# A change to a kernel

A Trainium2 kernel in raw Bass. Each change is traced through the code before it is run; then its result is given, and at the end why.

## The inputs

The reference program's inputs, by name, type and shape:

~~~text
x: float32 [4, 512, 512]
cond_2048: float32 [4, 512]
L0_attn_wq: float32 [512, 512]
L0_attn_wk: float32 [128, 512]
L0_attn_wv: float32 [128, 512]
L0_attn_wo: float32 [512, 512]
L0_cond2_W_ih: float32 [512, 1536]
L0_cond2_W_hh: float32 [512, 1536]
L0_cond2_b_ih: float32 [1536]
L0_cond2_b_hh: float32 [1536]
L0_ffn_gate_w: float32 [16, 512]
L0_ffn_w1: bfloat16 [16, 352, 512]
L0_ffn_w2: bfloat16 [16, 512, 352]
L0_ffn_w3: bfloat16 [16, 352, 512]
L0_ffn_sw1: bfloat16 [704, 512]
L0_ffn_sw2: bfloat16 [512, 704]
L0_ffn_sw3: bfloat16 [704, 512]
~~~

## The kernel

This version passes the check below. Parts that the changes do not touch are left out, as marked.

~~~python
from contextlib import ExitStack
import concourse.bass as bass
from concourse import mybir
P = 128
B, S, D = 4, 512, 512
NKV, G, HD = 8, 4, 16
E, TOPI, SI = 16, 352, 704
KT = D // P
ST = S // P
QT = NKV * G // 4
M3 = 3 * D // P
TB = 64
NBLK = S // TB
TOK = B * TB
ROWS = E * TOPI + SI
NCH = -(-ROWS // P)
PAIRS = TB // 2
SHARED, LOW = 32, 64
HALF = 2.0 ** 15
QS = 2.0 ** -4
CREDIT = 1
COLS, HALFC = 32, 16
ALU = mybir.AluOpType
ACT = mybir.ActivationFunctionType
AX = mybir.AxisListType
F32 = mybir.dt.float32
F16 = mybir.dt.float16
BF16 = mybir.dt.bfloat16
def build(nc, a):
    with ExitStack() as ctx:
        def keep(name, shape, dt):
            return ctx.enter_context(nc.sbuf_tensor(name, shape, dt))
        ps = ctx.enter_context(nc.psum_tensor("ps", [P, 8, 512], F32))
        x2T = keep("x2T", [P, KT, B, S], F32)
        whh = keep("whh", [P, 2, KT, 3 * D], F16)
        bias = keep("bias", [P, 2, M3], F32)
        gi_dram = nc.dram_tensor("gi_scratch", (NBLK, P, M3, B, TB), F32, kind="Internal").ap()
        nc.disable_value_cache = True
        attention(nc, a, ps, x2T, whh, bias, gi_dram)
        scan_and_ffn(nc, a, ps, x2T, whh, bias, gi_dram)
def attention(nc, a, ps, x2T, whh, bias, gi_dram):
    with ExitStack() as ctx:
        def sb(name, shape, dt):
            return ctx.enter_context(nc.sbuf_tensor(name, shape, dt))
        def sem(name):
            return ctx.enter_context(nc.semaphore(name))
        stage = sb("stage", [P, M3 * D], F32)
        wih = sb("wih", [P, 2, M3, KT, P], F16)
        sgq = sb("sgq", [P, KT, QT, P], F16)
        sgk = sb("sgk", [P, KT, 2, P], F16)
        sgv = sb("sgv", [P, KT, P], F16)
        sgo = sb("sgo", [P, QT, D], F16)
        sums = sb("sums", [P, 4], F32)
        wsc = sb("wsc", [P, 4], F32)
        cs = sb("cs", [P, 2], F32)
        ones = sb("ones", [P, P], F32)
        negI = sb("negI", [P, P], F16)
        mask = sb("mask", [P, 2, P], F16)
        sel = sb("sel", [P, 32, P], F16)
        cst = sb("cst", [P, 8], F32)
        xT = sb("xT", [P, KT, S], F32)
        grid = sb("grid", [P, D], F32)
        dist = sb("dist", [P, KT, D], F32)
        pairs = sb("pairs", [P, 2, 2, KT, S], F16)
        pairW, pairU = pairs[:, 0], pairs[:, 1]
        pairO = pairs[:].rearrange("p a s k t -> p (a s k t)").rearrange("p (s k t) -> p s k t", s=2, k=QT)
        pairX = sb("pairX", [P, 2, KT, S], F16)
        kq = sb("kq", [P, 2, 2, S], F16)
        qd = sb("qd", [P, 2, S], F16)
        qq = sb("qq", [P, QT, S], F16)
        va = sb("va", [P, ST, NKV, 2 * HD], F32)
        mx = sb("mx", [P, ST, QT * 4], F32)
        nm = sb("nm", [P, ST, QT * 4], F16)
        nmT = sb("nmT", [P, S], F16)
        ident = sb("ident", [P, P], F16)
        prob = sb("prob", [P, 3, 2, S], F32)
        den, rec, on = dist[:, 0], dist[:, 1], dist[:, 2:4]
        gis = stage
        w_in, w_cast, w_sign, w_free = sem("w_in"), sem("w_cast"), sem("w_sign"), sem("w_free")
        summed, total = sem("summed"), sem("total")
        grid_done, passed = sem("grid_done"), sem("passed")
        const_in, x_in, ready, ones_set = sem("const_in"), sem("x_in"), sem("ready"), sem("ones_set")
        dve_step, hat_abs, hat_done, hat_hi, hat_lo = (
            sem("dve_step"), sem("hat_abs"), sem("hat_done"), sem("hat_hi"), sem("hat_lo"))
        x_hi, x_lo = sem("x_hi"), sem("x_lo")
        job_done = sem("job_done")
        hi_done, lo_done = sem("hi_done"), sem("lo_done")
# ... lines 88 to 94 left out
        JOBS = G0 + M3
        LOWS = KT + 2 + QT
        GROUPS = QT * ST * 2
# ... lines 98 to 100 left out
        def job_bank(n):
            return ps[:, 4 + n % 2, :]
# ... lines 103 to 142 left out
        def _(act):
# ... lines 144 to 151 left out
            for n, (w, sg, size) in enumerate(pieces):
                act.wait_ge(w_in, 16 * (n + 3))
                flat = sg[:].rearrange("p a b c -> p (a b c)") if len(sg.shape) == 4 else sg[:].rearrange("p a b -> p (a b)")
                nc.scalar.activation(flat, stage[:, 0:size], ACT.Sign).then_inc(w_sign, 1)
            with act.Fori(0, B) as b:
# ... lines 157 to 198 left out
        def _(dve):
# ... lines 200 to 209 left out
            for n, (w, sg, size) in enumerate(pieces):
                dve.wait_ge(w_sign, n + 1)
                nc.vector.tensor_reduce(sums[:, n:n + 1], stage[:, 0:size], AX.X, ALU.add,
                                        apply_absolute_value=True).then_inc(w_free, 1)
            dve.wait_ge(w_free, 6)
            nc.vector.tensor_copy(wsc[:], sums[:]).then_inc(summed, 1)
# ... lines 216 to 219 left out
            def link(ins):
                setup[0] += 1
                ins.then_inc(dve_step, 1)
                dve.wait_ge(dve_step, setup[0])
            for n, count in enumerate((2 * D * D, 2 * P * D, P * D, D * D)):
                link(nc.vector.tensor_scalar(wsc[:, n:n + 1], ps[:, 7, n:n + 1], 1.0 / count, 1e-5, ALU.mult, ALU.max))
            link(nc.vector.tensor_tensor(cs[:, 0:1], wsc[:, 0:1], wsc[:, 1:2], ALU.mult))
            link(nc.vector.tensor_scalar(cs[:, 0:1], cs[:, 0:1], HD ** -0.5 / (QS * QS), None, ALU.mult))
            link(nc.vector.tensor_tensor(cs[:, 1:2], wsc[:, 2:3], wsc[:, 3:4], ALU.mult))
            nc.vector.tensor_copy(wsc[:, 0:2], cs[:]).then_inc(ready, 1)
            FIRST = setup[0]
            STEPS = 2 + 2 * QT
            with dve.Fori(0, B) as b:
                done = [0]
                def step(ins):
                    done[0] += 1
                    ins.then_inc(dve_step, 1)
                    dve.wait_ge(dve_step, b * STEPS + FIRST + done[0])
                dve.wait_ge(x_in, b * 32 + 32)
                step(nc.vector.tensor_scalar(grid[:], grid[:], 1.0, 0.5, ALU.add, ALU.mult))
                step(nc.vector.tensor_scalar(grid[:], grid[:], float(D - 1), 0.0, ALU.mult, ALU.max))
                nc.vector.tensor_scalar(grid[:], grid[:], float(D - 1), None, ALU.min).then_inc(grid_done, 1)
                dve.wait_ge(x_hi, b + 1)
                nc.vector.tensor_tensor(pairX[:, 1], xT[:], pairX[:, 0], ALU.subtract).then_inc(x_lo, 1)
                dve.wait_ge(hat_hi, b + 1)
                nc.vector.tensor_tensor(pairW[:, 1], dist[:], pairW[:, 0], ALU.subtract).then_inc(hat_lo, 1)
                for n in range(LOWS):
                    job = n if n < KT + 2 else n + 2
                    dve.wait_ge(hi_done, b * LOWS + n + 1)
                    dve.wait_ge(job_done, b * JOBS + job + 1 + CREDIT)
                    if n < KT:
                        last = nc.vector.tensor_tensor(pairU[:, 1, n], job_bank(job), pairU[:, 0, n], ALU.subtract)
                    elif n < KT + 2:
                        last = nc.vector.scalar_tensor_tensor(out=kq[:, 1, n - KT], in0=job_bank(job), scalar=QS,
                                                              in1=kq[:, 0, n - KT], op0=ALU.mult, op1=ALU.subtract)
                    else:
                        q = n - KT - 2
                        last = nc.vector.scalar_tensor_tensor(out=qq[:, q], in0=job_bank(job), scalar=QS,
                                                              in1=qd[:, q % 2], op0=ALU.mult, op1=ALU.add)
                    last.then_inc(lo_done, 1)
                for g in range(GROUPS):
# ... lines 261 to 266 left out
                dve.wait_ge(max_done, (b + 1) * GROUPS)
                nc.vector.tensor_scalar(nm[:], mx[:], -1.0, None, ALU.mult).then_inc(nm_done, 1)
                dve.wait_ge(nm_turned, b + 1)
                nc.vector.tensor_copy(nmT[0:32, :], ps[0:32, 6, 0:S // 2].bitcast(F16)).then_inc(nmT_done, 1)
                for t in range(QT):
# ... lines 272 to 276 left out
                    if t >= 2:
                        dve.wait_ge(o_lo, b * QT + t - 1)
                    nc.vector.tensor_tensor(on[:, t % 2], po, rec, ALU.mult).then_inc(on_done, 1)
                    dve.wait_ge(on_done, b * QT + t + 1 + CREDIT)
                for n in range(KT):
                    dve.wait_ge(job_done, b * JOBS + O0 + n + 1 + CREDIT)
                    nc.vector.scalar_tensor_tensor(out=x2T[:, n, bass.ds(b, 1), :].rearrange("p o s -> p (o s)"),
                                                   in0=job_bank(O0 + n), scalar=cs[:, 1:2], in1=xT[:, n],
                                                   op0=ALU.mult, op1=ALU.add).then_inc(x2_done, 1)
                for n in range(KT):
                    dve.wait_ge(x2_hi, b * KT + n + 1)
# ... lines 288 to 291 left out
        def _(pe):
            pe.sem_inc(job_done, CREDIT)
            pe.wait_ge(summed, 1)
            pe.wait_ge(ones_set, 1)
            pe.matmul(ps[:, 7, 0:4], ones[:], wsc[:], start=True, stop=True).then_inc(total, 1)
            pe.wait_ge(ready, 4)
            pe.wait_ge(const_in, 6 * 16)
            with pe.Fori(0, B) as b:
                def open_job(n):
# ... lines 301 to 309 left out
                    elif last < G0:
                        pe.wait_ge(x2_done, b * KT + last - O0 + 1 + CREDIT)
                    else:
                        pe.wait_ge(gi_done, b * M3 + last - G0 + 1 + CREDIT)
                def product(out, pairs, last_sem=None):
                    for i, (l, r) in enumerate(pairs):
                        mm = pe.matmul(out, l, r, start=(i == 0), stop=(i == len(pairs) - 1))
                    return mm
# ... lines 318 to 327 left out
                for n in range(2):
                    open_job(V0 + n)
                    for t in range(2):
                        at = (2 * n + t) * P
                        for k in range(KT):
                            for u in range(2):
                                mm = pe.matmul(job_bank(V0 + n)[:, t * P:(t + 1) * P], pairU[:, u, k, at:at + P], sgv[:, k],
                                               start=(t + k + u == 0), stop=(k == KT - 1 and u == 1), skip_group_check=True)
                    mm.then_inc(job_done, 1)
                for n in range(QT):
# ... lines 338 to 340 left out
                for g in range(GROUPS):
# ... lines 342 to 344 left out
                    if g >= 2:
                        pe.wait_ge(max_done, b * GROUPS + g - 1)
                    else:
                        pe.wait_ge(exp_done, b * GROUPS + CREDIT)
                    at = slice(st * P, (st + 1) * P)
                    for jj in range(2):
                        pe.matmul(ps[:, set_ + jj, at], negI[:], mask[:, 0], start=True, stop=False, skip_group_check=True)
                    for kk in range(2):
                        for jj in range(2):
                            r = slice(32 * (2 * (g % 2) + jj), 32 * (2 * (g % 2) + jj) + 32)
                            mm = pe.matmul(ps[:, set_ + jj, 0:(st + 1) * P], qq[r, tile, at], kq[r, kk, half, 0:(st + 1) * P],
                                           start=False, stop=(kk == 1), skip_group_check=True)
                    mm.then_inc(s_full, 1)
                pe.wait_ge(nm_done, b + 1)
# ... lines 359 to 362 left out
                def heads_out(g):
# ... lines 364 to 366 left out
                    if g % (2 * ST) == 0:
                        if tile >= 2:
                            pe.wait_ge(on_done, b * QT + tile - 1 + CREDIT)
                        else:
                            pe.wait_ge(on_done, b * QT + CREDIT)
                    for jj in range(2):
                        j = 2 * (g % 2) + jj
                        mm = pe.matmul(ps[32 * j:32 * j + 32, 6 + tile % 2, tt * P:S], va[:, tt, 4 * half + j],
                                       prob[:, g % 3, jj, tt * P:S], start=(tt == 0), stop=(tt == ST - 1), skip_group_check=True)
                    mm.then_inc(pv_done, 1)
                for g in range(GROUPS):
# ... lines 378 to 383 left out
                    for jj in range(2):
                        h = 4 * tile + 2 * (g % 2) + jj
                        pe.matmul(ps[:, set_ + jj, at], negI[:], mask[:, 1], start=True, stop=False, skip_group_check=True)
                        pe.matmul(ps[:, set_ + jj, tt * P:S], sel[:, h], nmT[:, tt * P:S], start=False, stop=False,
                                  skip_group_check=True)
                    for kk in range(2):
                        for jj in range(2):
                            r = slice(32 * (2 * (g % 2) + jj), 32 * (2 * (g % 2) + jj) + 32)
                            mm = pe.matmul(ps[:, set_ + jj, tt * P:S], kq[r, kk, half, at], qq[r, tile, tt * P:S],
                                           start=False, stop=(kk == 1), skip_group_check=True)
                    mm.then_inc(s_full, 1)
                    if g >= 1:
# ... lines 396 to 406 left out
def scan_and_ffn(nc, a, ps, x2T, whh, bias, gi_dram):
    with ExitStack() as ctx:
        def sb(name, shape, dt):
            return ctx.enter_context(nc.sbuf_tensor(name, shape, dt))
        def sem(name):
            return ctx.enter_context(nc.semaphore(name))
# ... lines 413 to 433 left out
        sg = sb("sg", [P, 2, TOK], F32)
        up1 = sb("up1", [P, TOK], F32)
        up2 = sb("up2", [P, TOK], F32)
        hidf = sb("hidf", [P, TOK], F32)
        hid = sb("hid", [P, 2, TOK], F16)
        xo = sb("xo", [P, KT, B, TB], F32)
# ... lines 440 to 442 left out
        identf = sb("identf", [P, P], F32)
        zero = sb("zero", [P, 512], F16)
        logit = sb("logit", [P, 2, E], F32)
        score = sb("score", [P, 2, E], F32)
# ... lines 447 to 455 left out
        h_ready, r_done, z_done, n_done = sem("h_ready"), sem("r_done"), sem("z_done"), sem("n_done")
        r_turned, z_turned, n_turned, n_scaled = sem("r_turned"), sem("z_turned"), sem("n_turned"), sem("n_scaled")
# ... lines 458 to 461 left out
        wsb_done = sem("wsb_done")
        sg_done, gated, hidf_done, hid_hi, hid_lo, hid_zero = (
            sem("sg_done"), sem("gated"), sem("hidf_done"), sem("hid_hi"), sem("hid_lo"), sem("hid_zero"))
        hf_ready, logit_done, logit_ready, scored, rstep = (
            sem("hf_ready"), sem("logit_done"), sem("logit_ready"), sem("scored"), sem("rstep"))
# ... lines 467 to 469 left out
        RB, ZB, NB, WB, YB, LB = 0, 1, 2, 4, 5, 7
        UB = (3, LB)
        hi, lo = hcur[:, :, 0:B], hcur[:, :, HALFC:HALFC + B]
        def parts_of(tile):
            return tile.rearrange("p k (s c) -> p k c s", c=HALFC)[:, :, 0:B]
        DOWNS = NCH + 1
        NINIT = 5
        FIRST_UP = 1
        GATED0 = 3
        GI_HALF = TB // 2
        LEAD, LAST = 2, PAIRS - 1
        MID = PAIRS // 2 - 1
        CEND = LEAD + NCH // 2
# ... lines 483 to 490 left out
            def gi_half(blk, half):
                t = slice(half * GI_HALF, (half + 1) * GI_HALF)
                sp.dma_start(gi[:, :, :, t], gi_dram[bass.ds(blk, 1), :, :, :, t].rearrange("o p m b t -> p (o m) b t")).then_inc(gi_in[half], 16)
            def w13_load(f, k, u):
                sp.wait_ge(up_done, f * NCH + k + CREDIT)
                sp.dma_start(w13[:, u], a["w13"][bass.ds(k, 1)].rearrange("o p (w k i) -> p (o w) k i", w=2, k=KT)).then_inc(w13_in[u], 16)
            def w2_load(f, k, u):
                sp.wait_ge(down_done, f * DOWNS + k + CREDIT)
                sp.dma_start(w2[:, u], a["w2"][bass.ds(k, 1)].rearrange("o p d -> p (o d)")).then_inc(w2_in[u], 16)
            def chunks(f):
                w13_load(f, 0, 0)
                with sp.Fori(0, NCH // 2 - 1) as i:
                    w13_load(f, 2 * i + 1, 1)
                    w2_load(f, 2 * i, 0)
                    w13_load(f, 2 * i + 2, 0)
                    w2_load(f, 2 * i + 1, 1)
                w13_load(f, NCH - 1, 1)
                w2_load(f, NCH - 2, 0)
                w2_load(f, NCH - 1, 1)
# ... lines 510 to 525 left out
        def _(pool):
# ... lines 527 to 531 left out
            nc.gpsimd.memset(w2[:], 0.0).then_inc(init, 1)
            nc.gpsimd.memset(zero[:], 0.0).then_inc(init, 1)
            pool.wait_ge(h_zero, 2)
            def gates(t, u):
                nc.gpsimd.tensor_copy(turn[:, u, :, :, 3 * HALFC:3 * HALFC + B].rearrange("p g k b -> p (g k) b"),
                                      gi[:, :, :, bass.ds(t, 1)].rearrange("p m b t -> p m (b t)")).then_inc(gates_set, 1)
            def copy_states(g, t):
                pool.wait_ge(h_ready, g + 2)
                pool.sem_inc(passed, 1)
                nc.gpsimd.tensor_copy(hb[:, :, :, :, bass.ds(t, 1)].rearrange("p s k b t -> p k s (b t)"),
                                      hcur[:].rearrange("p k (s c) -> p k s c", c=HALFC)[:, :, :, 0:B]).then_inc(copied, 1)
            def low_half(c):
                pool.wait_ge(hid_hi, c + 1)
                nc.gpsimd.tensor_tensor(hid[:, 1], hidf[:], hid[:, 0], ALU.subtract).then_inc(hid_lo, 1)
            def steps(blk, i0, i1, chunk):
                with pool.Fori(i0, i1) as i:
                    for u in range(2):
                        gates(2 * i + u + 1, 1 - u)
                        copy_states(blk * TB + 2 * i + u, 2 * i + u)
                        if chunk:
                            low_half((blk - 1) * NCH + 2 * (i - LEAD) + u)
            def first_gates(blk):
                pool.wait_ge(gi_in[0], blk * 16 + 16)
                pool.wait_ge(n_ready, blk * TB)
                pool.sem_inc(passed, 1)
                gates(0, 0)
            def second_half(blk):
                pool.wait_ge(gi_in[1], blk * 16 + 16)
                pool.sem_inc(passed, 1)
            def last_pair(blk):
                gates(TB - 1, 1)
                copy_states(blk * TB + TB - 2, TB - 2)
                copy_states(blk * TB + TB - 1, TB - 1)
            def clear_hidden(f):
                pool.wait_ge(hf_ready, f + 1)
                pool.wait_ge(down_done, f * DOWNS + CREDIT)
                pool.sem_inc(passed, 1)
                nc.gpsimd.memset(hid[:], 0.0).then_inc(hid_zero, 1)
            pool.wait_ge(gi_in[0], 16)
            gates(0, 0)
            steps(0, 0, MID, False)
            second_half(0)
            steps(0, MID, LAST, False)
            last_pair(0)
            with pool.Fori(1, NBLK) as blk:
                first_gates(blk)
                clear_hidden(blk - 1)
                steps(blk, 0, LEAD, False)
                steps(blk, LEAD, MID, True)
                second_half(blk)
                steps(blk, MID, CEND, True)
                steps(blk, CEND, LAST, False)
                last_pair(blk)
            clear_hidden(NBLK - 1)
        @block.scalar
        def _(act):
            act.sem_inc(out_done, 16)
            act.sem_inc(wsb_done, CREDIT)
            act.wait_ge(init_in, 5 * 16)
            nc.scalar.activation(score[:], ne[:], ACT.Sigmoid).then_inc(init, 1)
            def gate(c, u):
                act.wait_ge(gated, 2 * c - 1 + GATED0)
                act.wait_ge(weighed, c + 1)
                nc.scalar.copy(wsb[:], ps[:, WB, 0:TOK]).then_inc(wsb_done, 1)
                act.wait_ge(up_done, c + 1 + FIRST_UP + CREDIT)
                nc.scalar.activation(sg[:, u], ps[:, UB[u], 0:TOK], ACT.Sigmoid).then_inc(sg_done, 1)
            def high_half(c, downs):
                act.wait_ge(down_done, downs + CREDIT)
                act.wait_ge(hidf_done, c + 1 + CREDIT)
                nc.scalar.copy(hid[:, 0], hidf[:]).then_inc(hid_hi, 1)
            def early(g, c=None, downs=None):
                act.wait_ge(ur_ready, g + 1)
                nc.scalar.activation(r[:], ur[:], ACT.Sigmoid).then_inc(r_ready, 1)
                if c is not None:
                    high_half(c, downs)
                act.wait_ge(uz_ready, g + 1)
                nc.scalar.activation(omz[:], uz[:], ACT.Sigmoid, scale=-1.0).then_inc(z_ready, 1)
                nc.scalar.activation(z[:], uz[:], ACT.Sigmoid).then_inc(z_ready, 1)
            def late(g):
                act.wait_ge(n_ready, g + 1)
                nc.scalar.activation(cand[:], npre[:], ACT.Tanh).then_inc(cand_ready, 1)
            def steps(blk, i0, i1, chunk):
                with act.Fori(i0, i1) as i:
                    for u in range(2):
                        g = blk * TB + 2 * i + u
                        k = 2 * (i - LEAD) + u
                        late(g)
                        if chunk:
                            gate((blk - 1) * NCH + k, u)
                            early(g + 1, (blk - 1) * NCH + k, (blk - 1) * DOWNS + k + 1)
                        else:
                            early(g + 1)
            def score_experts(f):
                act.wait_ge(logit_ready, f + 1)
                nc.scalar.activation(score[:], logit[:], ACT.Sigmoid).then_inc(scored, 1)
            def weights_high(f):
                act.wait_ge(turned, f + 1)
                nc.scalar.copy(dwT[0:E], ps[0:E, LB, 128:128 + TOK]).then_inc(dwT_hi, 1)
            def send(f):
                act.wait_ge(out_ready, f + 1 + CREDIT)
                act.dma_start(a["out"][bass.ds(f, 1)].rearrange("o p n -> p (o n)"),
                              xo[:].rearrange("p k b t -> p (k b t)")).then_inc(out_done, 16)
            early(0)
            steps(0, 0, LAST, False)
            late(TB - 2)
            early(TB - 1)
            late(TB - 1)
            with act.Fori(1, NBLK) as blk:
                g = blk * TB
                early(g)
                late(g)
                score_experts(blk - 1)
                early(g + 1)
                late(g + 1)
                early(g + 2)
                late(g + 2)
                weights_high(blk - 1)
                early(g + 3)
                late(g + 3)
                early(g + 4)
                steps(blk, LEAD, CEND, True)
                steps(blk, CEND, LAST, False)
                late(g + TB - 2)
                early(g + TB - 1)
                late(g + TB - 1)
                send(blk - 1)
            score_experts(NBLK - 1)
            weights_high(NBLK - 1)
            with act.Fori(0, NCH // 2) as i:
                for u in range(2):
                    gate((NBLK - 1) * NCH + 2 * i + u, u)
                    high_half((NBLK - 1) * NCH + 2 * i + u, (NBLK - 1) * DOWNS + 2 * i + u + 1)
            send(NBLK - 1)
        @block.vector
        def _(dve):
            dve.sem_inc(hidf_done, CREDIT)
            dve.sem_inc(gated, GATED0)
            dve.sem_inc(out_ready, CREDIT)
            dve.wait_ge(init_in, 5 * 16)
            dve.wait_ge(dwT_zero, 1)
            nc.vector.memset(dwT[SHARED:SHARED + 1], 1.0).then_inc(init, 1)
            nc.vector.tensor_copy(gw[:, :, 0], gwf[:]).then_inc(rstep, 1)
            dve.wait_ge(h_zero, 2)
            nc.vector.tensor_copy(hi, h[:]).then_inc(rstep, 1)
            nc.vector.tensor_copy(turn_n[:, :, 2 * HALFC:2 * HALFC + B],
                                  bias[:, 1, 2 * KT:M3].unsqueeze(2).to_broadcast([P, KT, B])).then_inc(rstep, 1)
            dve.wait_ge(rstep, 3)
            nc.vector.tensor_tensor(gw[:, :, 1], gwf[:], gw[:, :, 0], ALU.subtract).then_inc(init, 1)
            nc.vector.tensor_tensor(lo, h[:], hi, ALU.subtract).then_inc(h_ready, 1)
            RSTEPS = 10
            def products(c, u):
                dve.wait_ge(hidf_done, c + CREDIT)
                dve.wait_ge(wsb_done, c + 1 + CREDIT)
                dve.wait_ge(sg_done, c + 1)
                nc.vector.tensor_tensor(up2[:], ps[:, UB[u], TOK:2 * TOK], wsb[:], ALU.mult).then_inc(gated, 1)
                nc.vector.tensor_tensor(up1[:], ps[:, UB[u], 0:TOK], sg[:, u], ALU.mult).then_inc(gated, 1)
            def early(g, u, c=None, cu=0):
                if c is not None:
                    products(c, cu)
                    dve.wait_ge(hid_lo, c + CREDIT)
                    dve.wait_ge(gated, c * 2 + 2 + GATED0)
                dve.wait_ge(r_done, g + 1)
                nc.vector.transpose(turn[:, u, 0, :, 0:COLS], ps[:, RB, 0:P].rearrange("p (k c) -> p k c", c=COLS)).then_inc(r_turned, 1)
                dve.wait_ge(r_turned, g + 1)
                dve.wait_ge(gates_set, g + 1)
                nc.vector.tensor_reduce(ur[:], parts_of(turn[:, u, 0]), AX.X, ALU.add).then_inc(ur_ready, 1)
                if c is not None:
                    nc.vector.tensor_tensor(hidf[:], up1[:], up2[:], ALU.mult).then_inc(hidf_done, 1)
                dve.wait_ge(z_done, g + 1)
                nc.vector.transpose(turn[:, u, 1, :, 0:COLS], ps[:, ZB, 0:P].rearrange("p (k c) -> p k c", c=COLS)).then_inc(z_turned, 1)
                dve.wait_ge(z_turned, g + 1)
                nc.vector.tensor_reduce(uz[:], parts_of(turn[:, u, 1]), AX.X, ALU.add).then_inc(uz_ready, 1)
            def late(g, u):
                dve.wait_ge(n_done, g + 1)
                nc.vector.transpose(turn_n[:, :, 0:COLS], ps[:, NB, 0:P].rearrange("p (k c) -> p k c", c=COLS)).then_inc(n_turned, 1)
                dve.wait_ge(n_turned, g + 1)
                dve.wait_ge(r_ready, g + 1)
                nc.vector.tensor_tensor(parts_of(turn[:, u, 2])[:, :, :, 0:3], parts_of(turn_n[:])[:, :, :, 0:3],
                                        r[:].unsqueeze(3).to_broadcast([P, KT, B, 3]), ALU.mult).then_inc(n_scaled, 1)
                dve.wait_ge(n_scaled, g + 1)
                nc.vector.tensor_reduce(npre[:], parts_of(turn[:, u, 2]), AX.X, ALU.add).then_inc(n_ready, 1)
                dve.wait_ge(copied, g + CREDIT)
                dve.wait_ge(z_ready, 2 * g + 2)
                nc.vector.tensor_tensor(zh[:], z[:], h[:], ALU.mult).then_inc(kept, 1)
                dve.wait_ge(kept, g + 1)
                dve.wait_ge(cand_ready, g + 1)
                nc.vector.tensor_tensor(fresh[:], cand[:], omz[:], ALU.mult).then_inc(fresh_done, 1)
                dve.wait_ge(fresh_done, g * 3 + 1)
                nc.vector.tensor_tensor(hi, fresh[:], zh[:], ALU.add).then_inc(fresh_done, 1)
                nc.vector.tensor_tensor(h[:], fresh[:], zh[:], ALU.add).then_inc(fresh_done, 1)
                dve.wait_ge(fresh_done, g * 3 + 3)
                nc.vector.tensor_tensor(lo, h[:], hi, ALU.subtract).then_inc(h_ready, 1)
            def gate_chunk(c, u):
                products(c, u)
                dve.wait_ge(hid_lo, c + CREDIT)
                dve.wait_ge(gated, c * 2 + 2 + GATED0)
                nc.vector.tensor_tensor(hidf[:], up1[:], up2[:], ALU.mult).then_inc(hidf_done, 1)
                dve.wait_ge(hid_hi, c + 1)
                nc.vector.tensor_tensor(hid[:, 1], hidf[:], hid[:, 0], ALU.subtract).then_inc(hid_lo, 1)
            def take_states(f):
                dve.wait_ge(copied, (f + 1) * TB + CREDIT)
                dve.wait_ge(up_done, f * NCH + FIRST_UP + CREDIT)
                nc.vector.tensor_copy(hf[:].rearrange("p s k t -> p (s k t)"), hb[:].rearrange("p s k b t -> p (s k b t)")).then_inc(hf_ready, 1)
            def take_logits(f):
                dve.wait_ge(logit_done, f + 1)
                nc.vector.tensor_reduce(logit[:], ps[:, LB, 0:4 * E].rearrange("p (t s e) -> p t e s", t=2, s=2), AX.X,
                                        ALU.add).then_inc(logit_ready, 1)
            def pick(f, n):
                done = [5 * n]
                def step(ins):
                    done[0] += 1
                    ins.then_inc(rstep, 1)
                    dve.wait_ge(rstep, f * RSTEPS + 3 + done[0])
                source = score if n == 0 else left
                step(nc.vector.tensor_reduce(best[:, n], source[:], AX.X, ALU.max))
                step(nc.vector.tensor_tensor(tie[:], source[:], best[:, n].unsqueeze(2).to_broadcast([P, 2, E]), ALU.is_equal))
                step(nc.vector.tensor_tensor(tie[:], tie[:], ne[:], ALU.mult))
                step(nc.vector.tensor_reduce(first[:], tie[:], AX.X, ALU.min))
                step(nc.vector.tensor_tensor(hit[:, n], tie[:], first[:].unsqueeze(2).to_broadcast([P, 2, E]), ALU.is_equal))
            def route_tokens(f):
                dve.wait_ge(scored, f + 1)
                pick(f, 0)
                nc.vector.scalar_tensor_tensor(out=left[:], in0=hit[:, 0], scalar=-4.0, in1=score[:],
                                               op0=ALU.mult, op1=ALU.add).then_inc(rtail, 1)
                dve.wait_ge(rtail, f * 5 + 1)
                pick(f, 1)
                nc.vector.tensor_tensor(hit[:, 0], hit[:, 0], hit[:, 1], ALU.add).then_inc(rtail, 1)
                nc.vector.tensor_tensor(best[:, 0], best[:, 0], best[:, 1], ALU.add).then_inc(rtail, 1)
                dve.wait_ge(rtail, f * 5 + 3)
                nc.vector.reciprocal(first[:], best[:, 0]).then_inc(rtail, 1)
                nc.vector.tensor_tensor(route[:], hit[:, 0], score[:], ALU.mult).then_inc(rtail, 1)
                dve.wait_ge(rtail, f * 5 + 5)
                nc.vector.tensor_tensor(left[:], route[:], first[:].unsqueeze(2).to_broadcast([P, 2, E]), ALU.mult).then_inc(routed, 1)
            def weights_low(f):
                dve.wait_ge(dwT_hi, f + 1)
                nc.vector.tensor_tensor(dwT[LOW:LOW + E], ps[0:E, LB, 128:128 + TOK], dwT[0:E], ALU.subtract).then_inc(dwT_lo, 1)
            def result(f):
                dve.wait_ge(down_done, (f + 1) * DOWNS + CREDIT)
                dve.wait_ge(out_done, f * 16 + 16)
                nc.vector.tensor_tensor(xo[:], ps[:, YB:YB + 2, :].rearrange("p y (k b t) -> p (y k) b t", k=2, b=B),
                                        x2T[:, :, :, bass.ds(f * TB, TB)], ALU.add).then_inc(out_ready, 1)
            def steps(blk, i0, i1, chunk):
                with dve.Fori(i0, i1) as i:
                    for u in range(2):
                        late(blk * TB + 2 * i + u, u)
                        early(blk * TB + 2 * i + u + 1, 1 - u,
                              (blk - 1) * NCH + 2 * (i - LEAD) + u if chunk else None, u)
            early(0, 0)
            steps(0, 0, LAST, False)
            late(TB - 2, 0)
            early(TB - 1, 1)
            late(TB - 1, 1)
            with dve.Fori(1, NBLK) as blk:
                g = blk * TB
                take_states(blk - 1)
                early(g, 0)
                late(g, 0)
                take_logits(blk - 1)
                early(g + 1, 1)
                late(g + 1, 1)
                route_tokens(blk - 1)
                early(g + 2, 0)
                late(g + 2, 0)
                weights_low(blk - 1)
                early(g + 3, 1)
                late(g + 3, 1)
                early(g + 4, 0)
                steps(blk, LEAD, CEND, True)
                steps(blk, CEND, LAST, False)
                late(g + TB - 2, 0)
                early(g + TB - 1, 1)
                result(blk - 1)
                late(g + TB - 1, 1)
            take_states(NBLK - 1)
            take_logits(NBLK - 1)
            route_tokens(NBLK - 1)
            weights_low(NBLK - 1)
            with dve.Fori(0, NCH // 2) as i:
                for u in range(2):
                    gate_chunk((NBLK - 1) * NCH + 2 * i + u, u)
            result(NBLK - 1)
        @block.tensor
        def _(pe):
            pe.wait_ge(init, NINIT)
            pe.wait_ge(init_in, 5 * 16)
            pe.sem_inc(up_done, CREDIT + FIRST_UP)
            pe.sem_inc(down_done, CREDIT)
            def scan_step(g):
                pe.wait_ge(h_ready, g + 1)
                for gate, (bank, done) in enumerate(((RB, r_done), (ZB, z_done), (NB, n_done))):
                    for k in range(KT):
                        for s in range(2):
                            for j in range(P // COLS):
                                at = gate * D + j * P
                                mm = pe.matmul(ps[j * COLS:(j + 1) * COLS, bank, 0:P], hcur[:, k], whh[:, s, k, at:at + P],
                                               start=(k + s == 0), stop=(k == KT - 1 and s == 1), skip_group_check=True)
                    mm.then_inc(done, 1)
            def up_opens(c, u, loads):
                pe.wait_ge(w13_in[u], loads * 16)
                pe.wait_ge(gated, 2 * c - 2 + GATED0)
                pe.wait_ge(wsb_done, c + CREDIT)
            def up(k, u):
                for w in range(2):
                    for kk in range(KT):
                        for s in range(2):
                            mm = pe.matmul(ps[:, UB[u], w * TOK:(w + 1) * TOK], w13[:, u, w, kk], hf[:, s, kk],
                                           start=(w + kk + s == 0), stop=(kk == KT - 1 and s == 1), skip_group_check=True)
                    if w == 0:
                        pe.matmul(ps[:, WB, 0:TOK], owner[:, bass.ds(k, 1)].rearrange("p o i -> p (o i)"), dwT[:],
                                  start=True, stop=True).then_inc(weighed, 1)
                mm.then_inc(up_done, 1)
            def down(c, slot, loads):
                pe.wait_ge(w2_in[slot], loads * 16 + 16)
                pe.wait_ge(hid_lo, c + CREDIT)
                for d in range(KT):
                    for s in range(2):
                        mm = pe.matmul(ps[:, YB + d // 2, (d % 2) * TOK:(d % 2 + 1) * TOK], w2[:, slot, d * P:(d + 1) * P],
                                       hid[:, s], start=False, stop=False, skip_group_check=True)
                mm.then_inc(down_done, 1)
            def logits(f):
                pe.wait_ge(hf_ready, f + 1)
                for t in range(2):
                    for k in range(KT):
                        for s in range(2):
                            mm = pe.matmul(ps[:, LB, t * 2 * E:(t + 1) * 2 * E], hf[:, s, k, t * P:(t + 1) * P],
                                           gw[:, k].rearrange("p s e -> p (s e)"), start=(t + k + s == 0),
                                           stop=(k == KT - 1 and s == 1), skip_group_check=True)
                mm.then_inc(logit_done, 1)
                pe.wait_ge(out_ready, f + CREDIT)
                for y in range(2):
                    pe.matmul(ps[:, YB + y, :], zero[:, 0:P], zero[:], start=True, stop=False, skip_group_check=True)
            def turn_weights(f):
                pe.wait_ge(routed, f + 1)
                for t in range(2):
                    mm = pe.transpose(ps[0:E, LB, (t + 1) * P:(t + 2) * P], left[:, t], identf[:])
                mm.then_inc(turned, 1)
            def start_chunks(f):
                pe.wait_ge(dwT_hi, f + 1)
                pe.wait_ge(dwT_lo, f + 1)
                pe.wait_ge(hid_zero, f + 1)
                pe.sem_inc(passed, 1)
            def steps(blk, i0, i1, chunk):
                with pe.Fori(i0, i1) as i:
                    for u in range(2):
                        c = (blk - 1) * NCH + 2 * (i - LEAD) + u
                        loads = (blk - 1) * (NCH // 2) + i - LEAD
                        if chunk:
                            up_opens(c, u, loads + 1)
                        scan_step(blk * TB + 2 * i + u)
                        if chunk:
                            up(2 * (i - LEAD) + u, u)
                            down(c, 1 - u, loads + u)
            steps(0, 0, PAIRS, False)
            with pe.Fori(1, NBLK) as blk:
                g = blk * TB
                scan_step(g)
                logits(blk - 1)
                scan_step(g + 1)
                scan_step(g + 2)
                turn_weights(blk - 1)
                scan_step(g + 3)
                start_chunks(blk - 1)
                steps(blk, LEAD, CEND, True)
                scan_step(g + 2 * CEND)
                down(blk * NCH, 1, blk * (NCH // 2))
                scan_step(g + 2 * CEND + 1)
                steps(blk, CEND + 1, PAIRS, False)
            f = NBLK - 1
            logits(f)
            turn_weights(f)
            start_chunks(f)
            with pe.Fori(0, NCH // 2) as i:
                for u in range(2):
                    loads = f * (NCH // 2) + i
                    up_opens(f * NCH + 2 * i + u, u, loads + 1)
                    up(2 * i + u, u)
                    down(f * NCH + 2 * i + u, 1 - u, loads + u)
            down(NBLK * NCH, 1, NBLK * (NCH // 2))
def kernel(x, cond_2048, L0_attn_wq, L0_attn_wk, L0_attn_wv, L0_attn_wo, L0_cond2_W_ih, L0_cond2_W_hh,
           L0_cond2_b_ih, L0_cond2_b_hh, L0_ffn_gate_w, L0_ffn_w1, L0_ffn_w2, L0_ffn_w3, L0_ffn_sw1,
           L0_ffn_sw2, L0_ffn_sw3):
    import numpy as np
    import concourse.bacc as bacc
    from concourse.bass_utils import run_bass_kernel_spmd
    unit = np.arange(D).reshape(P // COLS, KT, COLS).transpose(1, 0, 2).reshape(D)
    def rows(w):
        return w.reshape(-1, P, w.shape[-1]).transpose(1, 0, 2)
    wq = np.asarray(L0_attn_wq).reshape(2, 4, G, HD, D).transpose(4, 2, 0, 1, 3)
    wq = np.stack([wq, wq], axis=4).reshape(D, QT * P)
    wk = np.asarray(L0_attn_wk).reshape(2, 4, HD, D).transpose(3, 0, 1, 2)
    wk = np.stack([wk, wk], axis=3).reshape(D, 2 * P)
    wv = np.asarray(L0_attn_wv).T
    wo = np.asarray(L0_attn_wo).T.reshape(2, 4, G, HD, D).transpose(2, 0, 1, 3, 4)
    wo = np.stack([wo, np.zeros_like(wo)], axis=3).reshape(QT * P, D)
    def hidden(w, sw):
        flat = np.concatenate([np.asarray(w).reshape(E * TOPI, D), np.asarray(sw)])
        return np.concatenate([flat, np.zeros((NCH * P - ROWS, D), flat.dtype)])
    ups = [hidden(w, sw)[:, unit].reshape(NCH, P, KT, P).transpose(0, 3, 2, 1)
           for w, sw in ((L0_ffn_w1, L0_ffn_sw1), (L0_ffn_w3, L0_ffn_sw3))]
    w13 = np.stack(ups, axis=2).reshape(NCH, P, 2 * KT * P)
    w2 = hidden(np.asarray(L0_ffn_w2).transpose(0, 2, 1), np.asarray(L0_ffn_sw2).T).reshape(NCH, P, D)
    r = np.arange(P)
    owner = np.zeros((P, NCH * P), w13.dtype)
    for e in range(E):
        owner[e, e * TOPI:(e + 1) * TOPI] = 1
    owner[LOW:LOW + E] = owner[0:E]
    owner[SHARED, E * TOPI:ROWS] = 1
    sel = np.repeat(np.eye(P, 32, dtype=np.float16)[:, :, None], P, axis=2)
    cst = np.zeros((P, 8), np.float32)
    cst[:, 0:KT] = -(r[:, None] + P * np.arange(KT))
    cst[:, 4] = np.where(r % 32 >= HD, -QS, 0.0)
    arrays = {
        "xT": np.asarray(x).transpose(0, 2, 1),
        "cond": np.asarray(cond_2048),
        "h0": rows(np.asarray(cond_2048).T[unit]),
        "wq": rows(wq), "wk": rows(wk), "wv": rows(wv), "wo": rows(wo),
        "W_ih": rows(np.asarray(L0_cond2_W_ih).reshape(D, 3, D)[:, :, unit].reshape(D, 3 * D)),
        "W_hh": rows(np.asarray(L0_cond2_W_hh)[unit]),
        "bias": np.stack([np.asarray(v).reshape(3, D)[:, unit].reshape(M3, P).T for v in (L0_cond2_b_ih, L0_cond2_b_hh)], axis=1),
        "gate": rows(np.asarray(L0_ffn_gate_w).T[unit]),
        "w13": w13, "w2": w2, "owner": owner.reshape(P, NCH, P),
        "negI": (-HALF * np.eye(P)).astype(np.float16), "ident": np.eye(P, dtype=np.float16),
        "identf": np.eye(P, dtype=np.float32), "sel": sel, "cst": cst,
        "mask": np.stack([np.where(r[None, :] > r[:, None], HALF, 0.0), np.where(r[None, :] < r[:, None], HALF, 0.0)],
                         axis=1).astype(np.float16),
        "ne": np.broadcast_to(np.arange(E, dtype=np.float32) - 100, (P, 2, E)),
    }
    nc = bacc.Bacc("TRN2", target_bir_lowering=False, num_devices=1)
    a = {}
    for name, value in arrays.items():
        arrays[name] = value = np.ascontiguousarray(value)
        a[name] = nc.dram_tensor("in_" + name, value.shape, mybir.dt.from_np(value.dtype), kind="ExternalInput").ap()
    a["out"] = nc.dram_tensor("out", (NBLK, P, KT * B * TB), F32, kind="ExternalOutput").ap()
# ... lines 965 to 968 left out
~~~

## The check

Each version is built for the chip and then run in the instruction-level simulator with its race detector on. The run must end, and the outputs must be finite and agree with the reference within bounds. A version can fail by a data race, a semaphore race, a deadlock, NaN or inf, wrong values, a read of memory that it has not written, or a refusal by the build. The simulator fills memory that was never written with NaN and refuses most reads of bytes that still belong to an earlier tile.

## Change 1, to the kernel above

~~~diff
--- before.py
+++ after.py
@@ -20,6 +20,7 @@
 QS = 2.0 ** -4
 CREDIT = 1
 COLS, HALFC = 32, 16
+WARM = 8
 ALU = mybir.AluOpType
 ACT = mybir.ActivationFunctionType
 AX = mybir.AxisListType
@@ -600,10 +601,10 @@
                 act.wait_ge(hidf_done, c + 1 + CREDIT)
                 nc.scalar.copy(hid[:, 0], hidf[:]).then_inc(hid_hi, 1)
             def early(g, c=None, downs=None):
+                if c is not None:
+                    high_half(c, downs)
                 act.wait_ge(ur_ready, g + 1)
                 nc.scalar.activation(r[:], ur[:], ACT.Sigmoid).then_inc(r_ready, 1)
-                if c is not None:
-                    high_half(c, downs)
                 act.wait_ge(uz_ready, g + 1)
                 nc.scalar.activation(omz[:], uz[:], ACT.Sigmoid, scale=-1.0).then_inc(z_ready, 1)
                 nc.scalar.activation(z[:], uz[:], ACT.Sigmoid).then_inc(z_ready, 1)
@@ -690,13 +691,12 @@
                     products(c, cu)
                     dve.wait_ge(hid_lo, c + CREDIT)
                     dve.wait_ge(gated, c * 2 + 2 + GATED0)
+                    nc.vector.tensor_tensor(hidf[:], up1[:], up2[:], ALU.mult).then_inc(hidf_done, 1)
                 dve.wait_ge(r_done, g + 1)
                 nc.vector.transpose(turn[:, u, 0, :, 0:COLS], ps[:, RB, 0:P].rearrange("p (k c) -> p k c", c=COLS)).then_inc(r_turned, 1)
                 dve.wait_ge(r_turned, g + 1)
                 dve.wait_ge(gates_set, g + 1)
                 nc.vector.tensor_reduce(ur[:], parts_of(turn[:, u, 0]), AX.X, ALU.add).then_inc(ur_ready, 1)
-                if c is not None:
-                    nc.vector.tensor_tensor(hidf[:], up1[:], up2[:], ALU.mult).then_inc(hidf_done, 1)
                 dve.wait_ge(z_done, g + 1)
                 nc.vector.transpose(turn[:, u, 1, :, 0:COLS], ps[:, ZB, 0:P].rearrange("p (k c) -> p k c", c=COLS)).then_inc(z_turned, 1)
                 dve.wait_ge(z_turned, g + 1)
@@ -826,6 +826,9 @@
                                 mm = pe.matmul(ps[j * COLS:(j + 1) * COLS, bank, 0:P], hcur[:, k], whh[:, s, k, at:at + P],
                                                start=(k + s == 0), stop=(k == KT - 1 and s == 1), skip_group_check=True)
                     mm.then_inc(done, 1)
+            def warm():
+                for _ in range(WARM):
+                    pe.matmul(ps[:, WB, :], zero[:, 0:P], zero[:], start=True, stop=True, skip_group_check=True)
             def up_opens(c, u, loads):
                 pe.wait_ge(w13_in[u], loads * 16)
                 pe.wait_ge(gated, 2 * c - 2 + GATED0)
@@ -881,20 +884,25 @@
                         if chunk:
                             up(2 * (i - LEAD) + u, u)
                             down(c, 1 - u, loads + u)
+                        else:
+                            warm()
             steps(0, 0, PAIRS, False)
             with pe.Fori(1, NBLK) as blk:
                 g = blk * TB
                 scan_step(g)
                 logits(blk - 1)
                 scan_step(g + 1)
+                warm()
                 scan_step(g + 2)
                 turn_weights(blk - 1)
                 scan_step(g + 3)
+                warm()
                 start_chunks(blk - 1)
                 steps(blk, LEAD, CEND, True)
                 scan_step(g + 2 * CEND)
                 down(blk * NCH, 1, blk * (NCH // 2))
                 scan_step(g + 2 * CEND + 1)
+                warm()
                 steps(blk, CEND + 1, PAIRS, False)
             f = NBLK - 1
             logits(f)
~~~

### Trace

1. Hunks in order.
- `WARM = 8`: a new constant.
- ACT `early`: `high_half` (reads `hidf`, writes `hid[:, 0]`; waits `down_done`, `hidf_done`; increments `hid_hi`) moves above the `ur_ready` wait.
- DVE `early`: the `hidf` product (`hidf_done`) moves above the `r_done` wait.
- `warm()`: 8 matmuls of `zero` into `ps[:, WB, :]`, bank 4, 512 fp32 columns, no wait, no increment.
- `warm()` is called in chunkless `steps` and three times in the block loop.

2. Constants. ROWS = 6336, NCH = 50, DOWNS = 51, CEND = 27, PAIRS = 32. Block 1 has g = 64; chunk c sits with scan step 68 + c.

3. Operands of `warm`. `zero[:, 0:P]` and `zero[:]` are F16 in SBUF; the output fills one 2 KiB bank, the same form as the clear in `logits`. `nc.gpsimd.memset(zero[:], 0.0).then_inc(init, 1)` writes it, and PE starts with `pe.wait_ge(init, NINIT)`. Printed increments of `init`: two Pool, one ACT, two DVE, five in all. Lines 527 to 531 are left out.

4. DVE move: is `hidf` overwritten before its readers finish? `dve.wait_ge(hid_lo, c + CREDIT)` stands directly above and covers Pool's `low_half(c-1)`, which itself waited for `hid_hi` ≥ c. `gated` ≥ 2c+5 covers both products. The credit of `hid_lo` is not printed; these waits are unchanged. The removed position had no wait of its own.

5. ACT move: can a cycle form? Chunk c at step g: ACT runs `late(g)`, `gate(c)`, `high_half(c)`. It needs `hidf_done` ≥ c+2, from DVE `early(g+1)`, which needs only `wsb_done` and `sg_done` from `gate(c)` plus `hid_lo`. It needs `down_done` ≥ c+2 in block 1: PE's `down(c)` follows `up` and needs `hid_lo` ≥ c+1, from chunk c-1. Pool's `low_half(c-1)` precedes its wait on later `h_ready` values. None needs `ur_ready` g+2, so no cycle. The `down_done` wait moved along with the `hid[:, 0]` write.

6. Bank 4 accessors: PE's `owner` matmul (`weighed`), ACT's `nc.scalar.copy(wsb[:], ps[:, WB, 0:TOK]).then_inc(wsb_done, 1)`, now `warm`. Block 0's 64 warms meet no reader in this phase; the hand-over from attention's `job_bank` is left out. The Trainium skill, "PSUM — Partial Sum Buffer", states matmuls start and complete in program order, so the warm after `scan_step(g + 3)` lands before `up`'s `start=True` write, which overwrites columns 0:256.

7. Does the first warm after the chunks race the last `wsb` copy? Block 1, i = 26, u = 1: c = 49, `scan_step(117)`, `up(49, 1)`. Then `scan_step(118)`, `down(50, ...)`, `scan_step(119)`, `warm()`. `scan_step(119)` waits `h_ready` ≥ 120, the last instruction of DVE `late(118)`. DVE earlier ran `early(118, c=49)`, whose `products` waited `wsb_done` ≥ 51, the completion of copy 49. `down(50)` also waits `hid_lo` ≥ 51, downstream of the same copy. Closed. Later warms (steps 120 to 127, and 129, 131 of the next block) are further downstream; block 7 repeats this with c = 349. The tail has no warm.

8. Completion of warms against ACT's next copy: `weighed` rides on a later matmul, which completes after them. `act.wait_ge(weighed, c + 1)` closes it.

9. Neighbours on PE. `start_chunks` ends in `pe.sem_inc(passed, 1)`, now after a warm rather than after `scan_step`'s last matmul; no printed line waits on `passed`. Banks 5 and 6 keep their written-bits, since `start=True` clears only bank 4.

10. What the moved ACT waits used to carry. The `r` write keeps `ur_ready` ≥ g+1, behind DVE `late(g-1)`, whose read of `r` completed at the `n_scaled` wait. `ur` is rewritten after `late` waited `r_ready`. `sg[:, u]` and `wsb` writes keep `gated` ≥ 2c+2, products of c-1. For `omz` and `z`, `uz_ready` follows the `kept` and `fresh_done` waits. On DVE, `up1` and `up2` are rewritten after `dve.wait_ge(hidf_done, c + CREDIT)`. `hi`/`lo` and banks 0 to 2 are untouched.

11. Semaphore counts. Every increment count per trip is unchanged, and each moved semaphore keeps one incrementer in the same relative order. `hidf_done` c+2 is issued after `hid_lo` ≥ c+1, hence after ACT passed its wait for c+1. `hid_hi` c+1 follows `down(c)`, which waited for `low_half(c-1)`, itself past its `hid_hi` ≥ c wait.

12. Weighing. No fault was followed to a failure. The riskiest new access is the warm after `scan_step(g + 2 * CEND + 1)` overwriting bank 4 against ACT's last `wsb` copy, closed by `pe.wait_ge(h_ready, g + 1)` behind `dve.wait_ge(wsb_done, c + 1 + CREDIT)`. The forecast is a pass.

Verdict before the run: it passes the check (chance of passing: 85 in 100).

### Result

The version passed the check. It also gave the right result on a Trainium2 chip.

## Why change 1 passed

A near version failed with a data race:

~~~text
PsumBankConflict: PSUM bank conflict (core 0): PE WRITE(ps) and the earlier DVE READ(ps) both use PSUM bank 0, partitions 0-31, and nothing orders them: the earlier instruction is DVE instruction #491 and engine PE is only synchronized with DVE instructions through #490.
Prior Instruction I-6666 : DVE StreamTranspose wait:S[r_done]>=1 out=[dt.float32@turn_set:[[1536, 128], [64, 4], [1, 32]]] in=[dt.float32@ps_set:[[4096, 128], [1, 128]]]  update:S[r_turned]++1
[cut]
~~~

From that version to this one:

~~~diff
--- before.py
+++ after.py
@@ -21,5 +21,5 @@
 CREDIT = 1
 COLS, HALFC = 32, 16
-WARM = 10
+WARM = 8
 ALU = mybir.AluOpType
 ACT = mybir.ActivationFunctionType
@@ -829,5 +829,5 @@
             def warm():
                 for _ in range(WARM):
-                    pe.matmul(ps[:, RB, P:512], zero[:, 0:P], zero[:, 0:3 * P], start=True, stop=True, skip_group_check=True)
+                    pe.matmul(ps[:, WB, :], zero[:, 0:P], zero[:], start=True, stop=True, skip_group_check=True)
             def up_opens(c, u, loads):
                 pe.wait_ge(w13_in[u], loads * 16)
~~~

The riskiest addition is `warm()`, which has no wait of its own and runs right after `scan_step`. It is safe because of the bank it writes: `ps[:, WB, :]`. The only other engine to touch that bank in this phase is ACT, in `nc.scalar.copy(wsb[:], ps[:, WB, 0:TOK])`.

The closest warm follows `scan_step(g + 2 * CEND + 1)`, step 119 in block 1. Its `pe.wait_ge(h_ready, g + 1)` needs 120, raised by DVE `late(118)`. DVE had already passed `dve.wait_ge(wsb_done, c + 1 + CREDIT)`, 51 for chunk 49, the completion of the last copy.

The near version wrote `ps[:, RB, P:512]`. The message names bank 0 and I-6666, the DVE transpose of `ps[:, RB, 0:P]` waiting on `r_done` ≥ 1. The message names the writer only as PE. It is the warm after `scan_step(0)`: between `r_done` reaching 1 and the wait for `h_ready` ≥ 2, the warm is PE's only write to bank 0, and it waits for nothing. The columns were disjoint, yet the rule is per bank and quadrant: the message applies it, and the Trainium skill, "PSUM — Partial Sum Buffer", states that two engines on one bank and quadrant collide even at different addresses. `scan_step`'s own writes to `RB` are protected by the `h_ready` wait, which lies behind `dve.wait_ge(r_turned, g + 1)`. The near version on a chip: not run.

The trace in hindsight. Step 7 decided it, on step 6's list of bank 4's users; its numbers recount correctly.

Step 4, "stands directly above": the `gated` wait stands between the `hid_lo` wait and the moved product; both waits still precede it.

Step 5, "needs only `wsb_done` and `sg_done` from `gate(c)` plus `hid_lo`": DVE also waits on `hidf_done` ≥ c+1 and `gated` ≥ 2c+5, both raised by DVE itself, so no cycle results.

Step 10, "`gated` ≥ 2c+2, products of c-1": both products of c-1 give 2c+3. The value 2c+2 covers the `up2` product, the reader of `wsb`; `sg[:, u]` was last read by chunk c-2.

Steps 3, 4 and 6 rested on left-out lines: further `init` increments, the `hid_lo` credit, the hand-over of bank 4 from attention. The pass shows that the simulator met no fault there.

To carry over. When filler matmuls without a wait are added, list every other engine's access to the same PSUM bank, whatever the columns, and find a wait already on PE's queue that lies behind the completion of the last such access.
